# A change to a kernel

A Trainium2 kernel in raw Bass. Each change is traced through the code before it is run; then its result is given, and at the end why.

## The inputs

From the reference program:

~~~python
kernel_name = 'mk_prb_d1_jaxref_r8_7be27f'
_drawn_inputs = setup_inputs
def setup_inputs(seed: int=0):
    np.random.seed(seed)
    _w = jnp.asarray
    def _L0_attn_setup():
        import jax, jax.numpy as jnp
        import numpy as np
        N, L, D_IN, H, HD, D_OUT = (4, 256, 128, 16, 64, 128)
        DIM = H * HD
        key = jax.random.key(seed)
        ks = jax.random.split(key, 5)
        s_in = 1.0 / np.sqrt(D_IN)
        s_d = 1.0 / np.sqrt(DIM)
        return {'data': jax.random.normal(ks[0], (N, L, D_IN), jnp.float32), 'W_qkv': jax.random.uniform(ks[1], (D_IN, 3 * DIM), jnp.float32, -s_in, s_in), 'b_qkv': jax.random.uniform(ks[2], (3 * DIM,), jnp.float32, -s_in, s_in), 'W_out': jax.random.uniform(ks[3], (DIM, D_OUT), jnp.float32, -s_d, s_d), 'b_out': jax.random.uniform(ks[4], (D_OUT,), jnp.float32, -s_d, s_d)}
    _L0_attn_in = _L0_attn_setup()
    def _L0_ffn_setup():
        import jax, jax.numpy as jnp
        import numpy as np
        from jax import lax
        T, B, I, M, O = (32, 64, 128, 128, 128)
        def _xavier(key, shape):
            fan_out, fan_in = shape
            limit = float(np.sqrt(6.0 / (fan_in + fan_out)))
            return jax.random.uniform(key, shape, jnp.float32, -limit, limit)
        key = jax.random.key(seed)
        ks = jax.random.split(key, 9)
        x = jax.random.normal(ks[0], (T, B, I), jnp.float32)
        return {'x': x, 'wf': _xavier(ks[1], (M, I)), 'uf': _xavier(ks[2], (M, M)), 'bf': jnp.zeros((M,), jnp.float32), 'wi': _xavier(ks[3], (M, I)), 'ui': _xavier(ks[4], (M, M)), 'bi': jnp.zeros((M,), jnp.float32), 'wc': _xavier(ks[5], (M, I)), 'uc': _xavier(ks[6], (M, M)), 'bc': jnp.zeros((M,), jnp.float32), 'wo': _xavier(ks[7], (O, I)), 'uo': _xavier(ks[8], (O, M)), 'bo': jnp.zeros((O,), jnp.float32), 'in_c': jnp.zeros((M,), jnp.float32)}
    _L0_ffn_in = _L0_ffn_setup()
    _d = {'L0_attn_data': _L0_attn_in['data'], 'L0_attn_W_qkv': _L0_attn_in['W_qkv'], 'L0_attn_b_qkv': _L0_attn_in['b_qkv'], 'L0_attn_W_out': _L0_attn_in['W_out'], 'L0_attn_b_out': _L0_attn_in['b_out'], 'L0_ffn_wf': _L0_ffn_in['wf'], 'L0_ffn_uf': _L0_ffn_in['uf'], 'L0_ffn_bf': _L0_ffn_in['bf'], 'L0_ffn_wi': _L0_ffn_in['wi'], 'L0_ffn_ui': _L0_ffn_in['ui'], 'L0_ffn_bi': _L0_ffn_in['bi'], 'L0_ffn_wc': _L0_ffn_in['wc'], 'L0_ffn_uc': _L0_ffn_in['uc'], 'L0_ffn_bc': _L0_ffn_in['bc'], 'L0_ffn_wo': _L0_ffn_in['wo'], 'L0_ffn_uo': _L0_ffn_in['uo'], 'L0_ffn_bo': _L0_ffn_in['bo'], 'L0_ffn_in_c': _L0_ffn_in['in_c']}
    _x0 = _d['L0_attn_data']
    _d['L0_attn_data'] = jax.random.normal(jax.random.fold_in(jax.random.key(seed), 1), (8, 512, 128), dtype=_x0.dtype)
    del _x0
    return _d
def setup_inputs(seed=0):
    import zlib
    import numpy as np
    out = dict(_drawn_inputs(seed))
    spreads = {'L0_ffn_bf': (0.0, 0.736),
     'L0_ffn_bi': (0.0, 0.698),
     'L0_ffn_bc': (0.0, 0.1),
     'L0_ffn_bo': (0.0, 0.1),
     'L0_ffn_in_c': (0.0, 0.8)}
    factors = {'L0_attn_W_qkv': 3.775, 'L0_attn_b_out': 3.666}
    for name, (base, spread) in spreads.items():
        noise = np.random.default_rng([zlib.crc32(name.encode()), seed]).standard_normal(out[name].shape)
        drawn = base * np.exp(spread * noise) if base else spread * noise
        out[name] = jnp.asarray(drawn.astype(out[name].dtype))
    for name, factor in factors.items():
        out[name] = (out[name] * factor).astype(out[name].dtype)
    return out
~~~

## The kernel

This version passes the check below. Parts that the changes do not touch are left out, as marked.

~~~python
import concourse.bass as bass
from concourse import mybir
from contextlib import ExitStack
def build_block(nc, data, W_qkv, b_qkv, W_out, b_out, wf, uf, bf, wi, ui, bi, wc, uc, bc, wo, uo, bo, in_c, out):
    f32 = mybir.dt.float32
    f32r = mybir.dt.float32r
    ALU = mybir.AluOpType
    ACT = mybir.ActivationFunctionType
    AX = mybir.AxisListType
    P = 128
    N, L, D = data.shape
    DIM = W_qkv.shape[1] // 3
    PAIRS = DIM // P
    HD = P // 2
    TB = L // P
    SCALE = float(HD) ** -0.5
    EPS = 1e-5
    HALVES = 2
    STRETCHES = PAIRS // 2
    BIASES = 3 * PAIRS + 6
    B_V, B_OUT, B_F, B_I, B_C, B_O, IN_C = 2 * PAIRS, 3 * PAIRS, 25, 26, 27, 28, 29
    OWN = [slice(0, HD), slice(HD, P)]
    AUX = [slice(0, 1), slice(HD, HD + 1)]
    W_PARTS = (2, 0, 1)
# ... lines 25 to 28 left out
    with ctx:
        def sb(name, shape, dt=f32):
            return ctx.enter_context(nc.sbuf_tensor(name, shape, dt))
        def sem(name):
            return ctx.enter_context(nc.semaphore(name))
# ... lines 34 to 39 left out
        XH = sb("XH", [P, N, L], f32r)
        XL = sb("XL", [P, N, L], f32r)
        WH = sb("WH", [P, 3 * DIM], f32r)
        WL = sb("WL", [P, 3 * DIM], f32r)
        WO = sb("WO", [P, PAIRS, D])
        VALL = sb("VALL", [P, TB, DIM])
        XSH = sb("XSH", [P, L], f32r)
        XSL = sb("XSL", [P, L], f32r)
        QH = sb("QH", [P, 4, L], f32r)
        QL = sb("QL", [P, 4, L], f32r)
        KH = sb("KH", [P, 4, L], f32r)
        KL = sb("KL", [P, 4, L], f32r)
        MROW = sb("MROW", [P, 2, L], f32r)
        ONEROW = sb("ONEROW", [P, P], f32r)
        PSUMK = sb("PSUMK", [P, 2, 2, L])
        R16 = sb("R16", [P, L // 32])
        RD = sb("RD", [P, 2, L])
        AT = sb("AT", [P, PAIRS, L])
        OT = sb("OT", [P, L])
        TG = sb("TG", [P, L])
        RES = sb("RES", [P, TB, D])
        gwH = sb("gwH", [P, 8, P], f32r)
        gwL = sb("gwL", [P, 8, P], f32r)
        DH = sb("DH", [P, L], f32r)
        DL = sb("DL", [P, L], f32r)
        NM = sb("NM", [P, HD])
        TM = sb("TM", [4 * TB, P])
# ... lines 67 to 78 left out
        st = ctx.enter_context(nc.psum_tensor("st", [P, 2, 2, L], f32))
        mx = ctx.enter_context(nc.psum_tensor("mx", [P, 2, L], f32))
        pv = ctx.enter_context(nc.psum_tensor("pv", [P, L], f32))
        misc = ctx.enter_context(nc.psum_tensor("misc", [P, L], f32))
# ... lines 83 to 87 left out
        GATES = (0, 2, 1)
# ... lines 89 to 99 left out
        bn_part, bn_done, std_done, rstd_done, xn_done, xt_done, xh_done, xl_done = (
            sem("bn_part"), sem("bn_done"), sem("std_done"), sem("rstd_done"), sem("xn_done"), sem("xt_done"),
            sem("xh_done"), sem("xl_done"))
        wh_done, wl_done = sem("wh_done"), sem("wl_done")
        state_kept, v_half, p_half = sem("state_kept"), sem("v_half"), sem("p_half")
# ... lines 105 to 107 left out
        q_done, k_done, v_done, den_done, o_done, tr_done = (
            sem("q_done"), sem("k_done"), sem("v_done"), sem("den_done"), sem("o_done"), sem("tr_done"))
        st_done, mx_done, pv_done = sem("st_done"), sem("mx_done"), sem("pv_done")
        v_evac, q_hi, k_hi, exp_done, pv_evac, o_evac = (
            sem("v_evac"), sem("q_hi"), sem("k_hi"), sem("exp_done"),
            sem("pv_evac"), sem("o_evac"))
        q_lo, k_lo, red_done, max_turned, tm_done, den_used, r16_done, rd_done, out_done = (
            sem("q_lo"), sem("k_lo"), sem("red_done"), sem("max_turned"), sem("tm_done"), sem("den_used"), sem("r16_done"),
            sem("rd_done"), sem("out_done"))
        sum_part, sum_done, norm_done, last_norm = sem("sum_part"), sem("sum_done"), sem("norm_done"), sem("last_norm")
        d_m = sem("d_m")
        d_xs, d_res, out_rows = sem("d_xs"), sem("d_res"), sem("out_rows")
        def wait(eng, s, value):
            if not (isinstance(value, int) and value <= 0):
                eng.wait_ge(s, value)
        def placed(n, j):
            return (STRETCHES * n + j + 1) * 32
        def batches(eng, step):
            step(0, True, False)
            with eng.Fori(1, N - 1) as n:
                step(n, False, False)
            step(N - 1, False, True)
        block = ctx.enter_context(nc.Block())
        @block.sync
        def _(sp):
# ... lines 133 to 143 left out
            def stage_x(n):
                sp.wait_ge(xl_done, 1 if isinstance(n, int) and n == 0 else N)
                sp.dma_start(XSH[:, :].bitcast(f32), XH[:, n, :].bitcast(f32)).then_inc(d_xs, 16)
                sp.dma_start(XSL[:, :].bitcast(f32), XL[:, n, :].bitcast(f32)).then_inc(d_xs, 16)
            def place_max(n, j):
                sp.wait_ge(tm_done, STRETCHES * n + j + 1)
                sp.sem_inc(passed_sp, 1)
                for h in range(2):
                    sp.dma_start(MROW[AUX[h], :, :].bitcast(f32).rearrange("p a (b j) -> p (a b) j", j=P),
                                 TM[2 * TB * h:2 * TB * h + 2 * TB, :]).then_inc(d_m, 16)
            stage_x(0)
            sp.wait_ge(pads_set, 4)
            place_max(0, 0)
            def step(n, first, last):
                for j in range(STRETCHES):
                    if j == 0 and not first:
                        sp.wait_ge(state_lo, N + 1)
                        sp.dma_start(RES[:, :, :], data_t[:, n - 1, :, :]).then_inc(d_res, 16)
                    if j == 1 and not last:
                        sp.wait_ge(v_done, 8 * n + 8)
                        sp.wait_ge(q_done, 8 * n + 8)
                        sp.wait_ge(k_done, 8 * n + 8)
                        sp.sem_inc(passed_sp, 1)
                        stage_x(n + 1)
                    if not (last and j == 3):
                        place_max(n, j + 1)
                    if j == 1 and not first:
                        sp.wait_ge(out_done, n)
                        sp.sem_inc(passed_sp, 1)
                        sp.dma_start(out_t[:, n - 1, :, :], RES[:, :, :]).then_inc(out_rows, 16)
                    if j == 3 and not first:
                        sp.wait_ge(out_rows, 16 * n)
                        sp.sem_inc(passed_sp, 1)
# ... lines 177 to 182 left out
        def _(pool):
# ... lines 184 to 196 left out
            def lo_weights(order):
                i = W_PARTS[order]
                pool.wait_ge(wh_done, order + 1)
                nc.gpsimd.tensor_tensor(WL[:, i * DIM:(i + 1) * DIM], W_raw[:, i * DIM:(i + 1) * DIM],
                                        WH[:, i * DIM:(i + 1) * DIM], ALU.subtract).then_inc(wl_done, 1)
            for order in range(3):
                lo_weights(order)
            def normalise(t, s):
                pool.wait_ge(rd_done, t + 1)
                pool.wait_ge(pv_evac, t + 1)
                nc.gpsimd.tensor_tensor(AT[:, s % PAIRS, :], AT[:, s % PAIRS, :], RD[:, s % 2, :],
                                        ALU.mult).then_inc(norm_done, 1)
            def first_sum(t, s):
                pool.wait_ge(exp_done, 4 * t + 2)
                wait(pool, den_done, t - 1)
                e = probs[:, s % 2, :, :, :]
                nc.gpsimd.tensor_tensor(PSUMK[:, s % 2, :, :], e[:, :, 0, :], e[:, :, 1, :], ALU.add).then_inc(sum_part, 1)
            def second_sum(t, s):
                pool.wait_ge(exp_done, 4 * t + 3)
                pool.wait_ge(sum_part, 2 * t + 1)
                nc.gpsimd.tensor_tensor(PSUMK[:, s % 2, :, :], PSUMK[:, s % 2, :, :], probs[:, s % 2, :, 2, :],
                                        ALU.add).then_inc(sum_part, 1)
            def third_sum(t, s):
                pool.wait_ge(exp_done, 4 * t + 4)
                pool.wait_ge(sum_part, 2 * t + 2)
                nc.gpsimd.tensor_tensor(PSUMK[:, s % 2, :, :], PSUMK[:, s % 2, :, :], probs[:, s % 2, :, 3, :],
                                        ALU.add).then_inc(sum_done, 1)
            def step(n, first, last):
                for j in range(STRETCHES):
                    s, t = 2 * j, 8 * n + 2 * j
                    if not (first and j == 0):
                        normalise(t - 1, s - 1)
                    for k in range(2):
                        first_sum(t + k, s + k)
                        second_sum(t + k, s + k)
                        third_sum(t + k, s + k)
                    normalise(t, s)
            batches(pool, step)
        @block.scalar
        def _(act):
            act.wait_ge(bias_tr, 1)
            nc.scalar.copy(bcol[:, 0:BIASES], misc[:, 0:BIASES]).then_inc(bias_col, 1)
            def deviation(n0, n1):
                act.wait_ge(bn_done, TB * n1)
                act.wait_ge(eps_set, 1)
                nc.scalar.activation(std[:, n0:n1, :], mv[:, n0:n1, :, 1], ACT.Sqrt, bias=epst[:, :]).then_inc(std_done, 1)
            def hi_x(n):
                act.wait_ge(xt_done, n + 1)
                nc.scalar.copy(XH[:, n, :], x_banks[n]).then_inc(xh_done, 1)
            def hi_weights(order):
                i = W_PARTS[order]
                act.wait_ge(ld_W[i], 16)
                nc.scalar.copy(WH[:, i * DIM:(i + 1) * DIM], W_raw[:, i * DIM:(i + 1) * DIM]).then_inc(wh_done, 1)
            def tanh_gate(s, k):
                g = GATES[k]
                act.wait_ge(gate_done, 3 * s + k + 1)
                nc.scalar.activation(tg if g == 2 else gate_banks[k], gate_banks[k], ACT.Tanh,
                                     bias=bcol[:, B_C:B_C + 1] if g == 2 else bhalf[:, g:g + 1],
                                     scale=1.0 if g == 2 else 0.5).then_inc(t_done, 1)
            def hi_state(step, source=misc[:, :]):
                act.wait_ge(state_done, step + 1)
                nc.scalar.copy(DH[:, :], source).then_inc(state_hi, 1)
            def keep_state(s):
                act.wait_ge(state_done, s + 2)
                nc.scalar.copy(state, misc[:, :]).then_inc(state_kept, 1)
            def tanh_h(n):
                act.wait_ge(h_done, n + 1)
                nc.scalar.activation(OT[:, :], misc[:, :], ACT.Tanh, bias=bcol[:, B_O:B_O + 1]).then_inc(ht_done, 1)
            def hi_q(t, s, source):
                act.wait_ge(q_done, t + 1)
                wait(act, st_done, 4 * t - 12)
                nc.scalar.activation(QH[:, s % 4, :], source, ACT.Identity,
                                     bias=bcol[:, s % PAIRS:s % PAIRS + 1]).then_inc(q_hi, 1)
            def hi_k(t, s, source):
                act.wait_ge(k_done, t + 1)
                wait(act, st_done, 4 * t - 12)
                nc.scalar.activation(KH[:, s % 4, :], source, ACT.Identity,
                                     bias=bcol[:, PAIRS + s % PAIRS:PAIRS + s % PAIRS + 1]).then_inc(k_hi, 1)
            def evac_v(projected, half, tb, source):
                act.wait_ge(v_done, projected)
                nc.scalar.copy(VALL[:, tb, half * L:(half + 1) * L], source).then_inc(v_evac, 1)
            def evac_pv(n, t, s):
                act.wait_ge(pv_done, t + 1)
                if s == 0:
                    wait(act, o_done, n)
                nc.scalar.copy(AT[:, s % PAIRS, :], value_banks[s % 2]).then_inc(pv_evac, 1)
            def exps(t, s, u):
                act.wait_ge(st_done, 4 * t + u + 1)
                if u == 0:
                    wait(act, pv_done, t - 1)
                    wait(act, sum_done, t - 1)
                nc.scalar.activation(probs[:, s % 2, :, u, :], st[:, u % 2, :, :], ACT.Exp,
                                     scale=SCALE).then_inc(exp_done, 1)
            deviation(0, 2)
            hi_weights(0)
# ... lines 292 to 294 left out
            hi_weights(2)
            for tb in range(TB):
                evac_v(tb + 1, 0, tb, first_v[tb])
            deviation(2, N)
            for s in range(3):
                hi_q(s, s, first_q[s])
                hi_k(s, s, first_k[s])
            for n in range(2, N):
                hi_x(n)
                if n >= 6:
                    k = n - 6
                    act.wait_ge(gw_tr, k + 1)
                    nc.scalar.mul(gwH[:, 4 * k:4 * k + 4, :], w_banks[k].rearrange("p (w m) -> p w m", m=P),
                                  0.5 if k else 1.0).then_inc(gw_hi, 1)
            hi_q(3, 3, first_q[3])
            hi_k(3, 3, first_k[3])
# ... lines 311 to 314 left out
            def evac_values(t, j):
                for k in range(2):
                    evac_v(6 + t, 1 if j < 2 else 0, 2 * (j % 2) + k, value_banks[k])
            def recur(s):
                for k in range(3):
                    tanh_gate(s, k)
            def step(n, first, last):
                for j in range(STRETCHES):
                    s, t = 2 * j, 8 * n + 2 * j
                    ahead = not (last and j >= 2)
                    if not (first and j == 0):
                        evac_pv(n, t - 1, s - 1)
                    exps(t, s, 0)
                    exps(t, s, 1)
                    exps(t, s, 2)
                    if first:
                        evac_values(t, j)
                    exps(t, s, 3)
                    if first:
                        recur(s)
                    for u in range(TB):
                        exps(t + 1, s + 1, u)
                    if first:
                        keep_state(s)
                        hi_state(s + 1)
                    if ahead:
                        if not first:
                            evac_values(t, j)
                        for k in range(2):
                            hi_q(t + 4 + k, s + 4 + k, q_banks[k])
                            hi_k(t + 4 + k, s + 4 + k, k_banks[k])
                    if first:
                        recur(s + 1)
                    if j == 0 and not first:
                        tanh_h(n - 1)
                    if last and j == 3:
                        tanh_h(N - 1)
                    if first:
                        keep_state(s + 1)
                        hi_state(s + 2)
# ... lines 355 to 358 left out
        def _(dve):
            nc.vector.memset(epst[:, :], EPS).then_inc(eps_set, 1)
            def moments(m):
                for k in range(2):
                    n = 2 * m + k
                    for b in range(TB):
                        nc.vector.bn_stats(stats[:, n, b, :], x_all[:, n, b, :]).then_inc(bn_part, 1)
                for k in range(2):
                    n = 2 * m + k
                    for b in range(TB):
                        dve.wait_ge(bn_part, TB * n + b + 1)
                        nc.vector.bn_aggr(mv[:, n, b, :], stats[:, n, b, :]).then_inc(bn_done, 1)
            def inverse_deviation(count, n0, n1):
                dve.wait_ge(std_done, count)
                nc.vector.reciprocal(rstd[:, n0:n1, :], std[:, n0:n1, :]).then_inc(rstd_done, 1)
            def standardise(n):
                dve.wait_ge(rstd_done, 1 if n < 2 else 2)
                wait(dve, xt_done, n - 3)
                for b in range(TB):
                    nc.vector.tensor_scalar(xn[n % 4][:, b, :], x_all[:, n, b, :], mv[:, n, b, 0:1], rstd[:, n, b:b + 1],
                                            ALU.subtract, ALU.mult).then_inc(xn_done, 1)
            def lo_x(n):
                dve.wait_ge(xh_done, n + 1)
                nc.vector.tensor_tensor(XL[:, n, :], x_banks[n], XH[:, n, :], ALU.subtract).then_inc(xl_done, 1)
            def lo_state(step, source=misc[:, :]):
                dve.wait_ge(state_hi, step + 1)
                nc.vector.tensor_tensor(DL[:, :], source, DH[:, :], ALU.subtract).then_inc(state_lo, 1)
            def forget(s):
                dve.wait_ge(t_done, 3 * s + 1)
                wait(dve, state_kept, s)
                nc.vector.scalar_tensor_tensor(tf, gate_banks[0], 1.0, state, ALU.add, ALU.mult).then_inc(ab_done, 1)
            def admit(s):
                dve.wait_ge(t_done, 3 * s + 3)
                nc.vector.scalar_tensor_tensor(misc[:, :], misc[:, :], 1.0, tg, ALU.add, ALU.mult).then_inc(ab_done, 1)
            def update(s):
                dve.wait_ge(ab_done, 2 * s + 2)
                nc.vector.scalar_tensor_tensor(misc[:, :], tf, 0.5, misc[:, :], ALU.mult, ALU.add).then_inc(state_done, 1)
            def lo_k(t, s, source):
                dve.wait_ge(k_hi, t + 1)
                nc.vector.scalar_tensor_tensor(KL[:, s % 4, :], source,
                                               bcol[:, PAIRS + s % PAIRS:PAIRS + s % PAIRS + 1],
                                               KH[:, s % 4, :], ALU.add, ALU.subtract).then_inc(k_lo, 1)
            def lo_q(t, s, source):
                dve.wait_ge(q_hi, t + 1)
                nc.vector.scalar_tensor_tensor(QL[:, s % 4, :], source, bcol[:, s % PAIRS:s % PAIRS + 1],
                                               QH[:, s % 4, :], ALU.add, ALU.subtract).then_inc(q_lo, 1)
            def maxima(t, s, b, turned=0):
                wait(dve, max_turned, turned)
                dve.wait_ge(mx_done, 4 * t + b + 1)
                nc.vector.tensor_reduce(NM[:, 0:4 * TB].rearrange("p (h a b) -> p h a b", h=2, a=2)[:, :, s % 2, b],
                                        mx[:, :, :], AX.X, ALU.max, negate=True).then_inc(red_done, 1)
            def take_max(count):
                dve.wait_ge(max_turned, count + 1)
                wait(dve, d_m, 32 * count)
                nc.vector.tensor_copy(TM[:, :], mx[0:4 * TB, 0, 0:P]).then_inc(tm_done, 1)
            def divisors(t, s, source):
                r = RD[:, s % 2, :]
                dve.wait_ge(den_done, t + 1)
                wait(dve, norm_done, t - 1)
                nc.vector.transpose(r, source).then_inc(den_used, 1)
                dve.wait_ge(den_used, t + 1)
                nc.vector.reciprocal(R16[:, :], r.rearrange("p (c j) -> p c j", j=32)[:, :, 0]).then_inc(r16_done, 1)
                dve.wait_ge(r16_done, t + 1)
                nc.vector.transpose(r.rearrange("p (c j) -> p c j", j=32),
                                    R16[:, :].unsqueeze(2).to_broadcast([P, L // 32, 32])).then_inc(rd_done, 1)
            def join(n, last=False):
                dve.wait_ge(o_done, n + 1)
                dve.wait_ge(ht_done, n + 1)
                nc.vector.scalar_tensor_tensor(OT[:, :], (mx[:, 0, :] if last else mx[:, 1, :]), bfin[:, :], OT[:, :], ALU.add,
                                               ALU.add).then_inc(o_evac, 1)
            def finish(n):
                dve.wait_ge(tr_done, n + 1)
                dve.wait_ge(d_res, 16 * n + 16)
                nc.vector.tensor_tensor(RES[:, :, :], misc[:, :].rearrange("p (b d) -> p b d", d=D), RES[:, :, :],
                                        ALU.add).then_inc(out_done, 1)
            def lo_gates(k):
                dve.wait_ge(gw_hi, k + 1)
                nc.vector.scalar_tensor_tensor(gwL[:, 4 * k:4 * k + 4, :],
                                               w_banks[k].rearrange("p (w m) -> p w m", m=P), 0.5 if k else 1.0,
                                               gwH[:, 4 * k:4 * k + 4, :], ALU.mult, ALU.subtract).then_inc(gw_lo, 1)
            dve.wait_ge(ld_x0, 16)
# ... lines 440 to 478 left out
            lo_state(0, state)
            def step(n, first, last):
                for j in range(STRETCHES):
                    s, t = 2 * j, 8 * n + 2 * j
                    ahead = not (last and j >= 2)
                    coming = not (last and j == 3)
                    if coming:
                        maxima(t + 2, s + 2, 0, STRETCHES * n + j + 1)
                        for b in range(1, TB):
                            maxima(t + 2, s + 2, b)
                    if first:
                        forget(s)
                        admit(s)
                        update(s)
                    if coming:
                        for b in range(TB - 1):
                            maxima(t + 3, s + 3, b)
                    if first:
                        lo_state(s + 1)
                    if coming:
                        maxima(t + 3, s + 3, 3)
                    if ahead:
                        for k in range(2):
                            lo_q(t + 4 + k, s + 4 + k, q_banks[k])
                            lo_k(t + 4 + k, s + 4 + k, k_banks[k])
                    if first:
                        forget(s + 1)
                        admit(s + 1)
                    if j == 0 and not first:
                        join(n - 1)
                    if j == 1 and not first:
                        finish(n - 1)
                    if coming:
                        take_max(STRETCHES * n + j + 1)
                    if first:
                        update(s + 1)
                        lo_state(s + 2)
                    divisors(t, s, mx[:, 1, :])
                    divisors(t + 1, s + 1, mx[:, 0, :] if coming else st[:, 0, 0, :])
            batches(dve, step)
            dve.wait_ge(pv_done, 8 * N)
            dve.wait_ge(rd_done, 8 * N)
            nc.vector.tensor_tensor(AT[:, PAIRS - 1, :], misc[:, :], RD[:, 1, :], ALU.mult).then_inc(last_norm, 1)
            join(N - 1, True)
            finish(N - 1)
        @block.tensor
        def _(pe):
            def product(dst, terms):
                for i, (stationary, moving) in enumerate(terms):
                    last = nc.tensor.matmul(dst, stationary, moving, start=(i == 0), stop=(i == len(terms) - 1))
                return last
            pe.wait_ge(id1, 1)
            pe.wait_ge(ld_b, 16 * 7)
            nc.tensor.transpose(misc[:, 0:BIASES], brow[0:BIASES, :], ident[0:BIASES, 0:BIASES]).then_inc(bias_tr, 1)
            def turn_x(n):
                pe.wait_ge(xn_done, TB * n + TB)
                if n == 2:
                    pe.wait_ge(v_evac, TB)
                if n == 4:
                    pe.wait_ge(q_lo, 1)
                if n == 5:
                    pe.wait_ge(k_lo, 1)
                if n >= 6:
                    pe.wait_ge(xl_done, n - 3)
                for b in range(TB):
                    last = nc.tensor.transpose(x_banks[n][:, b * P:(b + 1) * P], xn[n % 4][:, b, :], ident[:, :])
                last.then_inc(xt_done, 1)
            def recurrence(g, n, done, at, dst=misc):
                for i, (stationary, moving) in enumerate([(gwH[:, g, :], XH[:, n, :]), (gwL[:, g, :], XH[:, n, :]),
                                                          (gwH[:, g, :], XL[:, n, :]), (gwH[:, 4 + g, :], DH[:, :]),
                                                          (gwL[:, 4 + g, :], DH[:, :]), (gwH[:, 4 + g, :], DL[:, :])]):
                    if i == 3:
                        pe.wait_ge(state_hi, at + 1)
                        pe.wait_ge(state_lo, at + 1)
                    last = nc.tensor.matmul(dst[:, :], stationary, moving, start=(i == 0), stop=(i == 5))
                last.then_inc(done, 1)
            def project(n, s, column, done, dst):
                nn = n + s // PAIRS
                c = slice(column + (s % PAIRS) * P, column + (s % PAIRS) * P + P)
                product(dst[:, :], [(WH[:, c], XH[:, nn, :]), (WL[:, c], XH[:, nn, :]),
                                     (WH[:, c], XL[:, nn, :])]).then_inc(done, 1)
            def pair_of_halves(groups, swap, done):
                for i in range(3):
                    for h in range(2):
                        dst, terms = groups[h ^ swap]
                        stationary, moving = terms[i]
                        last = nc.tensor.matmul(dst, stationary[OWN[h], :], moving[OWN[h], :], start=(swap == 0 and i == 0),
                                                stop=(swap == 1 and i == 2))
                        if i == 2:
                            last.then_inc(done[h ^ swap], 1)
            def project_pair(s, k, swap):
                groups = []
                for column, dst in ((0, q_banks[k]), (DIM, k_banks[k])):
                    c = slice(column + (s % PAIRS) * P, column + (s % PAIRS) * P + P)
                    groups.append((dst, [(WH[:, c], XSH), (WL[:, c], XSH), (WH[:, c], XSL)]))
                pair_of_halves(groups, swap, (q_done, k_done) if swap else (p_half, p_half))
            def project_values(half, tb, swap, n, j):
                if swap:
                    pe.wait_ge(v_half, 8 * n + 2 * j + 2)
                elif j == 2:
                    pe.wait_ge(d_xs, 32 * n + 64)
                c = slice(2 * DIM + half * L, 2 * DIM + (half + 1) * L)
                groups = []
                for k in range(2):
                    b = slice((tb + k) * P, (tb + k + 1) * P)
                    groups.append((value_banks[k], [(XSH[:, b], WH[:, c]), (XSL[:, b], WH[:, c]), (XSH[:, b], WL[:, c])]))
                pair_of_halves(groups, swap, (v_done, v_done) if swap else (v_half, v_half))
            def project_v(half, tb, hi=XSH, lo=XSL, dst=misc):
                c = slice(2 * DIM + half * L, 2 * DIM + (half + 1) * L)
                b = slice(tb * P, (tb + 1) * P)
                product(dst[:, :], [(hi[:, b], WH[:, c]), (lo[:, b], WH[:, c]),
                                    (hi[:, b], WL[:, c])]).then_inc(v_done, 1)
            def score_maxima(t, s, b):
                if b == 0:
                    pe.wait_ge(q_hi, t + 1)
                    pe.wait_ge(k_hi, t + 1)
                wait(pe, red_done, 4 * t + b)
                for h in range(2):
                    last = nc.tensor.matmul(mx[:, h, :], QH[OWN[h], s % 4, b * P:(b + 1) * P], KH[OWN[h], s % 4, :],
                                            start=True, stop=True)
                last.then_inc(mx_done, 1)
            def turn_max(t):
                pe.wait_ge(red_done, 4 * t + 8)
                nc.tensor.matmul(mx[0:HD, 0, 0:P], NM[:, :], ident[:, :], start=True, stop=True).then_inc(max_turned, 1)
            def scores(n, t, s, u, parts=range(4)):
                b = slice(u * P, (u + 1) * P)
                terms = ((KH, QH), (KH, QL), (KL, QH))
                if 0 in parts:
                    wait(pe, exp_done, 4 * t + u - 1)
                for i in parts:
                    if i < 3:
                        k, q = terms[i]
                        for h in range(2):
                            nc.tensor.matmul(st[:, u % 2, h, :], k[OWN[h], s % 4, b], q[OWN[h], s % 4, :],
                                             start=(i == 0), stop=False)
                    else:
                        if u == 0 and s % 2 == 0:
                            pe.wait_ge(d_m, placed(n, s // 2))
                        for h in range(2):
                            last = nc.tensor.matmul(st[:, u % 2, h, :], ONEROW[OWN[h], :], MROW[OWN[h], s % 2, :],
                                                    start=False, stop=True)
                        last.then_inc(st_done, 1)
            def values(n, t, s, blocks=range(TB)):
                for kb in blocks:
                    for h in range(2):
                        last = nc.tensor.matmul(value_banks[s % 2][OWN[h], :],
                                                VALL[:, kb, s * P + h * HD:s * P + (h + 1) * HD],
                                                probs[:, s % 2, h, kb, :], start=(kb == 0), stop=(kb == TB - 1))
                    if kb == TB - 1:
                        last.then_inc(pv_done, 1)
            def sums(t, s, dst):
                pe.wait_ge(sum_done, t + 1)
                for h in range(2):
                    last = nc.tensor.matmul(dst[OWN[h], :], ones[:, :], PSUMK[:, s % 2, h, :], start=True, stop=True)
                last.then_inc(den_done, 1)
            def project_out(dst, pairs=range(PAIRS)):
                for c in pairs:
                    last = nc.tensor.matmul(dst, WO[:, c, :], AT[:, c, :], start=(c == 0), stop=(c == PAIRS - 1))
                if c == PAIRS - 1:
                    last.then_inc(o_done, 1)
            def turn_out(n):
                pe.wait_ge(o_evac, n + 1)
                for b in range(TB):
                    last = nc.tensor.transpose(misc[:, b * P:(b + 1) * P], OT[:, b * P:(b + 1) * P], ident[:, :])
                last.then_inc(tr_done, 1)
            def turn_gates(k):
                pe.wait_ge(ld_w, 16 * 8)
                for i in range(4):
                    last = nc.tensor.transpose(w_banks[k][:, i * P:(i + 1) * P], w_raw[:, 4 * k + i, :], ident[:, :])
                last.then_inc(gw_tr, 1)
            turn_x(0)
            turn_x(1)
            pe.wait_ge(xl_done, 1)
            pe.wait_ge(wl_done, 1)
            for tb in range(TB):
                project_v(0, tb, XH[:, 0, :], XL[:, 0, :], first_v[tb])
            pe.wait_ge(bias_col, 1)
            for s in range(3):
                wait(pe, v_evac, 2 * s)
                if s == 2:
                    pe.wait_ge(xl_done, 2)
                pe.wait_ge(wl_done, 2)
                project(0, s, 0, q_done, first_q[s])
                pe.wait_ge(wl_done, 3)
                project(0, s, DIM, k_done, first_k[s])
            for n in range(2, 6):
                turn_x(n)
                if n == 4:
                    pe.wait_ge(ld_wo, 16)
                    pe.wait_ge(q_lo, 2)
                    for c in range(PAIRS):
                        last = nc.tensor.matmul(st[:, 0, 0, 0:1], WO[:, c, :], bcol[:, B_V + c:B_V + c + 1],
                                                start=(c == 0), stop=(c == PAIRS - 1))
                    last.then_inc(bias_fold, 1)
            pe.wait_ge(q_lo, 3)
            pe.wait_ge(k_lo, 3)
            for m in range(4):
                score_maxima(0, 0, m)
                if m < 2:
                    turn_x(6 + m)
                if m == 1:
                    turn_gates(0)
                    pe.wait_ge(bias_fin, 1)
                    turn_gates(1)
            pe.wait_ge(xl_done, 6)
            project(0, 3, 0, q_done, first_q[3])
            project(0, 3, DIM, k_done, first_k[3])
            for m in range(4):
                score_maxima(1, 1, m)
            pe.wait_ge(pads_nm, 1)
            turn_max(0)
            pe.wait_ge(ones_set, 1)
            pe.wait_ge(pads_set, 4)
            pe.wait_ge(d_xs, 32)
            pe.wait_ge(xl_done, N)
            pe.wait_ge(gw_lo, 2)
            def gates(s, evacuated):
                recurrence(0, s, gate_done, s, gate_banks[0])
                pe.wait_ge(red_done, evacuated)
                recurrence(2, s, gate_done, s, gate_banks[1])
                recurrence(1, s, gate_done, s, gate_banks[2])
            def step(n, first, last):
                for j in range(STRETCHES):
                    s, t = 2 * j, 8 * n + 2 * j
                    ahead = not (last and j >= 2)
                    coming = not (last and j == 3)
                    if coming:
                        pe.wait_ge(tm_done, STRETCHES * n + j + 1)
                        wait(pe, den_used, t)
                        score_maxima(t + 2, s + 2, 0)
                        pe.wait_ge(q_lo, t + 4)
                        pe.wait_ge(k_lo, t + 4)
                    scores(n, t, s, 0)
                    if first:
                        scores(n, t, s, 1, (0, 1, 2))
                        score_maxima(t + 2, s + 2, 1)
                        scores(n, t, s, 1, (3,))
                        wait(pe, pv_evac, t)
                        project_values(1 if j < 2 else 0, 2 * (j % 2), 0, n, j)
                        scores(n, t, s, 2, (0, 1))
                        score_maxima(t + 2, s + 2, 2)
                        scores(n, t, s, 2, (2, 3))
                        project_values(1 if j < 2 else 0, 2 * (j % 2), 1, n, j)
                        scores(n, t, s, 3, (0, 1))
                        score_maxima(t + 2, s + 2, 3)
                        scores(n, t, s, 3, (2, 3))
                        pe.wait_ge(v_evac, 6 + t)
                        gates(s, 4 * (t + 3))
                        scores(n, t + 1, s + 1, 0)
                        pe.wait_ge(t_done, 3 * s + 2)
                        score_maxima(t + 3, s + 3, 0)
                        scores(n, t + 1, s + 1, 1)
                        scores(n, t + 1, s + 1, 2)
                        scores(n, t + 1, s + 1, 3, (0, 1))
                        score_maxima(t + 3, s + 3, 1)
                        scores(n, t + 1, s + 1, 3, (2, 3))
                    else:
                        scores(n, t, s, 1)
                        if coming:
                            score_maxima(t + 2, s + 2, 1)
                        if ahead:
                            wait(pe, pv_evac, t)
                            project_values(1 if j < 2 else 0, 2 * (j % 2), 0, n, j)
                        scores(n, t, s, 2)
                        if coming:
                            score_maxima(t + 2, s + 2, 2)
                        scores(n, t, s, 3)
                        scores(n, t + 1, s + 1, 0, (0, 1))
                        if coming:
                            score_maxima(t + 2, s + 2, 3)
                        scores(n, t + 1, s + 1, 0, (2, 3))
                        scores(n, t + 1, s + 1, 1)
                        if coming:
                            score_maxima(t + 3, s + 3, 0)
                        scores(n, t + 1, s + 1, 2)
                        scores(n, t + 1, s + 1, 3, (0, 1, 2))
                        if coming:
                            score_maxima(t + 3, s + 3, 1)
                        scores(n, t + 1, s + 1, 3, (3,))
                        if ahead:
                            project_values(1 if j < 2 else 0, 2 * (j % 2), 1, n, j)
                    if ahead:
                        pe.wait_ge(exp_done, 4 * t + 7)
                        project_pair(s + 4, 0, 0)
                    if coming:
                        score_maxima(t + 3, s + 3, 2)
                    if ahead:
                        pe.wait_ge(exp_done, 4 * t + 8)
                        project_pair(s + 5, 1, 0)
                        pe.wait_ge(p_half, 4 * (STRETCHES * n + j) + 2)
                        project_pair(s + 4, 0, 1)
                        pe.wait_ge(p_half, 4 * (STRETCHES * n + j) + 4)
                        project_pair(s + 5, 1, 1)
                    if coming:
                        score_maxima(t + 3, s + 3, 3)
                    if first:
                        pe.wait_ge(ab_done, 2 * s + 2)
                        pe.wait_ge(state_kept, s + 1)
                        gates(s + 1, 4 * (t + 4))
                    if j == 0 and not first:
                        pe.wait_ge(v_evac, 6 + t)
                        recurrence(3, n - 1, h_done, N)
                        pe.wait_ge(red_done, 4 * (t + 4))
                        pe.wait_ge(norm_done, 8 * n)
                        project_out(mx[:, 1, :])
                    if j == 1 and not first:
                        pe.wait_ge(v_evac, 6 + t)
                        turn_out(n - 1)
                    if last and j == 3:
                        pe.wait_ge(pv_evac, t)
                        recurrence(3, N - 1, h_done, N)
                        pe.wait_ge(norm_done, 8 * N - 2)
                        project_out(mx[:, 0, :], range(PAIRS - 2))
                    if first:
                        pe.wait_ge(ab_done, 2 * s + 3)
                    elif ahead:
                        pe.wait_ge(v_evac, 6 + t)
                    else:
                        pe.wait_ge(pv_evac, t)
                    pe.wait_ge(exp_done, 4 * t + 4)
                    pe.wait_ge(v_evac, 8 * n + (4 if j < 2 else 8))
                    values(n, t, s, (0, 1))
                    if coming:
                        turn_max(t + 2)
                    values(n, t, s, (2, 3))
                    if first:
                        pe.wait_ge(t_done, 3 * s + 5)
                    elif j == 0:
                        pe.wait_ge(o_evac, n)
                    if coming:
                        pe.wait_ge(red_done, 4 * (t + 4))
                    sums(t, s, mx[:, 1, :])
                    if first:
                        pe.wait_ge(state_lo, s + 3)
                        pe.wait_ge(state_kept, s + 2)
                    elif j == 0:
                        pe.wait_ge(ht_done, n)
                    elif j == 1:
                        pe.wait_ge(out_done, n)
                    elif last and j == 3:
                        pe.wait_ge(ht_done, N)
                    pe.wait_ge(exp_done, 4 * t + 8)
                    if coming:
                        values(n, t + 1, s + 1, (0, 1))
                        pe.wait_ge(tm_done, STRETCHES * n + j + 2)
                        sums(t + 1, s + 1, mx[:, 0, :])
                        values(n, t + 1, s + 1, (2, 3))
                    else:
                        sums(t + 1, s + 1, st[:, 0, 0, :])
                        values(n, t + 1, s + 1)
# ... lines 829 to 834 left out
_INS = ['L0_attn_data', 'L0_attn_W_qkv', 'L0_attn_b_qkv', 'L0_attn_W_out', 'L0_attn_b_out', 'L0_ffn_wf', 'L0_ffn_uf',
        'L0_ffn_bf', 'L0_ffn_wi', 'L0_ffn_ui', 'L0_ffn_bi', 'L0_ffn_wc', 'L0_ffn_uc', 'L0_ffn_bc', 'L0_ffn_wo',
        'L0_ffn_uo', 'L0_ffn_bo', 'L0_ffn_in_c']
def kernel(**inputs):
# ... lines 839 to 844 left out
    for name in _INS:
        a = _np.ascontiguousarray(inputs[name])
        arrays[f"in_{name}_dram"] = a
        args.append(nc.dram_tensor(f"in_{name}_dram", a.shape, _mybir.dt.from_np(a.dtype), kind="ExternalInput").ap())
    shape = arrays["in_L0_attn_data_dram"].shape
    args.append(nc.dram_tensor("out_dram", shape, _mybir.dt.float32, kind="ExternalOutput").ap())
# ... lines 851 to 854 left out
~~~

## The check

Each version is built for the chip and then run in the instruction-level simulator with its race detector on. The run must end, and the outputs must be finite and agree with the reference within bounds. A version can fail by a data race, a semaphore race, a deadlock, NaN or inf, wrong values, a read of memory that it has not written, or a refusal by the build. The simulator fills memory that was never written with NaN and refuses most reads of bytes that still belong to an earlier tile.

## Change 1, to the kernel above

~~~diff
--- before.py
+++ after.py
@@ -557,32 +557,42 @@
                 c = slice(column + (s % PAIRS) * P, column + (s % PAIRS) * P + P)
                 product(dst[:, :], [(WH[:, c], XH[:, nn, :]), (WL[:, c], XH[:, nn, :]),
                                      (WH[:, c], XL[:, nn, :])]).then_inc(done, 1)
-            def pair_of_halves(groups, swap, done):
-                for i in range(3):
+            def pair_of_halves(groups, slots, halved, done):
+                for slot in slots:
+                    swap, i = slot // 3, slot % 3
                     for h in range(2):
                         dst, terms = groups[h ^ swap]
                         stationary, moving = terms[i]
-                        last = nc.tensor.matmul(dst, stationary[OWN[h], :], moving[OWN[h], :], start=(swap == 0 and i == 0),
-                                                stop=(swap == 1 and i == 2))
-                        if i == 2:
+                        last = nc.tensor.matmul(dst, stationary[OWN[h], :], moving[OWN[h], :], start=(slot == 0),
+                                                stop=(slot == 5))
+                        if slot == 2:
+                            last.then_inc(halved, 1)
+                        if slot == 5:
                             last.then_inc(done[h ^ swap], 1)
-            def project_pair(s, k, swap):
+            def project_pair(s, k, t, slots):
                 groups = []
                 for column, dst in ((0, q_banks[k]), (DIM, k_banks[k])):
                     c = slice(column + (s % PAIRS) * P, column + (s % PAIRS) * P + P)
                     groups.append((dst, [(WH[:, c], XSH), (WL[:, c], XSH), (WH[:, c], XSL)]))
-                pair_of_halves(groups, swap, (q_done, k_done) if swap else (p_half, p_half))
-            def project_values(half, tb, swap, n, j):
-                if swap:
-                    pe.wait_ge(v_half, 8 * n + 2 * j + 2)
-                elif j == 2:
-                    pe.wait_ge(d_xs, 32 * n + 64)
+                if 0 in slots:
+                    pe.wait_ge(exp_done, 4 * t + 7 + k)
+                if 3 in slots:
+                    pe.wait_ge(p_half, 2 * t + 2 + 2 * k)
+                pair_of_halves(groups, slots, p_half, (q_done, k_done))
+            def project_values(t, j, slots, staged):
+                half, tb = 1 if j < 2 else 0, 2 * (j % 2)
                 c = slice(2 * DIM + half * L, 2 * DIM + (half + 1) * L)
                 groups = []
                 for k in range(2):
                     b = slice((tb + k) * P, (tb + k + 1) * P)
                     groups.append((value_banks[k], [(XSH[:, b], WH[:, c]), (XSL[:, b], WH[:, c]), (XSH[:, b], WL[:, c])]))
-                pair_of_halves(groups, swap, (v_done, v_done) if swap else (v_half, v_half))
+                if 0 in slots:
+                    wait(pe, pv_evac, t)
+                    if j == 2:
+                        pe.wait_ge(d_xs, staged)
+                if 3 in slots:
+                    pe.wait_ge(v_half, t + 2)
+                pair_of_halves(groups, slots, v_half, (v_done, v_done))
             def project_v(half, tb, hi=XSH, lo=XSL, dst=misc):
                 c = slice(2 * DIM + half * L, 2 * DIM + (half + 1) * L)
                 b = slice(tb * P, (tb + 1) * P)
@@ -713,12 +723,11 @@
                         scores(n, t, s, 1, (0, 1, 2))
                         score_maxima(t + 2, s + 2, 1)
                         scores(n, t, s, 1, (3,))
-                        wait(pe, pv_evac, t)
-                        project_values(1 if j < 2 else 0, 2 * (j % 2), 0, n, j)
+                        project_values(t, j, (0, 1, 2), 64)
                         scores(n, t, s, 2, (0, 1))
                         score_maxima(t + 2, s + 2, 2)
                         scores(n, t, s, 2, (2, 3))
-                        project_values(1 if j < 2 else 0, 2 * (j % 2), 1, n, j)
+                        project_values(t, j, (3, 4, 5), 0)
                         scores(n, t, s, 3, (0, 1))
                         score_maxima(t + 2, s + 2, 3)
                         scores(n, t, s, 3, (2, 3))
@@ -733,42 +742,45 @@
                         score_maxima(t + 3, s + 3, 1)
                         scores(n, t + 1, s + 1, 3, (2, 3))
                     else:
+                        staged = 32 * n + 64
                         scores(n, t, s, 1)
                         if coming:
                             score_maxima(t + 2, s + 2, 1)
                         if ahead:
-                            wait(pe, pv_evac, t)
-                            project_values(1 if j < 2 else 0, 2 * (j % 2), 0, n, j)
+                            project_values(t, j, (0,), staged)
                         scores(n, t, s, 2)
+                        scores(n, t, s, 3, (0, 1))
                         if coming:
                             score_maxima(t + 2, s + 2, 2)
-                        scores(n, t, s, 3)
-                        scores(n, t + 1, s + 1, 0, (0, 1))
+                        if ahead:
+                            project_values(t, j, (1,), staged)
+                        scores(n, t, s, 3, (2, 3))
+                        scores(n, t + 1, s + 1, 0)
                         if coming:
                             score_maxima(t + 2, s + 2, 3)
-                        scores(n, t + 1, s + 1, 0, (2, 3))
+                        if ahead:
+                            project_values(t, j, (2,), staged)
                         scores(n, t + 1, s + 1, 1)
+                        scores(n, t + 1, s + 1, 2, (0, 1))
                         if coming:
                             score_maxima(t + 3, s + 3, 0)
-                        scores(n, t + 1, s + 1, 2)
-                        scores(n, t + 1, s + 1, 3, (0, 1, 2))
+                        scores(n, t + 1, s + 1, 2, (2, 3))
+                        if ahead:
+                            project_values(t, j, (3,), staged)
+                        scores(n, t + 1, s + 1, 3)
                         if coming:
                             score_maxima(t + 3, s + 3, 1)
-                        scores(n, t + 1, s + 1, 3, (3,))
-                        if ahead:
-                            project_values(1 if j < 2 else 0, 2 * (j % 2), 1, n, j)
                     if ahead:
-                        pe.wait_ge(exp_done, 4 * t + 7)
-                        project_pair(s + 4, 0, 0)
+                        project_pair(s + 4, 0, t, (0, 1, 2))
+                        if not first:
+                            project_values(t, j, (4, 5), 0)
+                        project_pair(s + 5, 1, t, (0, 1))
                     if coming:
                         score_maxima(t + 3, s + 3, 2)
                     if ahead:
-                        pe.wait_ge(exp_done, 4 * t + 8)
-                        project_pair(s + 5, 1, 0)
-                        pe.wait_ge(p_half, 4 * (STRETCHES * n + j) + 2)
-                        project_pair(s + 4, 0, 1)
-                        pe.wait_ge(p_half, 4 * (STRETCHES * n + j) + 4)
-                        project_pair(s + 5, 1, 1)
+                        project_pair(s + 5, 1, t, (2,))
+                        project_pair(s + 4, 0, t, (3, 4, 5))
+                        project_pair(s + 5, 1, t, (3, 4, 5))
                     if coming:
                         score_maxima(t + 3, s + 3, 3)
                     if first:
~~~

### Trace

1. Hunks in order.
 - `pair_of_halves(groups, slots, halved, done)`: six slots replace the swap/i pair. Touches start and stop flags, `v_half`/`p_half`, and `v_done`/`q_done`/`k_done`.
 - `project_pair(s, k, t, slots)`: the `exp_done` and `p_half` waits move inside.
 - `project_values(t, j, slots, staged)`: the `pv_evac` wait moves inside, beside the `d_xs` and `v_half` waits already there.
 - First branch: the same two halves, called as (0,1,2) and (3,4,5).
 - Other branch: value slots 0, 1, 2, 3 are spread between scores and maxima, and score parts are re-cut.
 - `ahead` block: pair 0 slots 0-2, value slots 4-5, pair 1 slots 0-1, a maximum, pair 1 slot 2, then both second halves.

2. Slot arithmetic. `swap, i = slot // 3, slot % 3` gives slots 0-2 as swap 0 with i 0-2, and slots 3-5 as swap 1 with i 0-2. `start=(slot == 0)` equals the old `swap == 0 and i == 0`; `stop=(slot == 5)` equals the old stop. At slot 2 both h trips run `last.then_inc(halved, 1)`, two increments, as before. At slot 5, h=0 increments `done[1]` and h=1 increments `done[0]`, as before. The flags and totals are the same.

3. Is every slot issued exactly once per stretch? When first, values get (0,1,2) and (3,4,5), and `if not first` suppresses (4,5). Otherwise (0,), (1,), (2,), (3,) and (4,5), all under `ahead`. Pair 0 gets (0,1,2) and (3,4,5); pair 1 gets (0,1), (2,) and (3,4,5). For n=N-1=7 and j>=2, `ahead` is false and none is issued. No term is dropped or doubled.

4. Wait numbers. Old `p_half` thresholds were 4*(4n+j)+2 and +4. With t=8n+2j the new 2t+2+2k is 16n+4j+2+2k. For n=0, j=0 this gives 2 and 4; for n=3, j=1 (t=26), 54 and 56 on both forms; for n=7, j=1 (t=58), 118 and 120. `v_half` t+2 equals 8n+2j+2. `exp_done` 4t+7+k gives the old 4t+7 and 4t+8. `staged` is 32n+64; the first branch passes 64 for n=0. The zero passed with slots 3-5 is never read, since the `d_xs` wait needs slot 0.

5. Do row tiles collide inside a value bank? Slots 0-2 write group 0 from rows 0-63 and group 1 from rows 64-127; slots 3-5 swap them. The Trainium skill's PSUM page says two TensorE writes from different row tiles into one bank and quadrant may not overlap. Before slot 3, `pe.wait_ge(v_half, t + 2)` requires both slot-2 matmuls to complete. Slots 4-5 use the same row tiles as slot 3, so splitting them off needs no further wait.

6. The same for the pairs. Pair 1's slot 2 now comes just before pair 0's slot 3. Pair 0 waits for 2t+2, reached by its own slot 2; pair 1 waits for 2t+4, reached by its slot 2, already issued. Neither waits for a later instruction. The definitions of `q_banks` and `k_banks` are left out (partly left out: kernel); the order of first halves is unchanged and each keeps its exp wait, so their reuse is guarded as before.

7. Value groups stay open longer in n>=1. Does anything clear their bits meanwhile? `first_mm` clears a bank's bits over the written quadrants. Between slot 0 and slots 4-5 PE issues scores into `st`, maxima into `mx`, and pair 0's first half, whose exp waits mark it as reusing score banks. Writers of `pv` and `misc` (`values`, `recurrence(3, ...)`, `turn_out`) come later; the first waits `v_evac, 6 + t`. Each bank is also a whole 512-column fp32 bank, shared with no other group. The partial sums survive.

8. Is the bank free at slot 0? `wait(pe, pv_evac, t)` remains under `0 in slots`, at the same place. It covers ScalarE's evacuation of t-1. At j=2, after the previous stretch, `misc` was also guarded by `out_done` before `values(t+1)`. Nothing reads the value banks until `v_done` reaches 6+t, now signalled after the first half of pair 0.

9. Staged input. For n=3, j=1, SP waits for `v_done`, `q_done` and `k_done` at 32 before `stage_x(4)` overwrites `XSH`/`XSL`. `v_done` is 6+26=32 after value slot 5; `q_done` is 4+28=32 after pair 1 slot 5. All readers are under those counts. At j=2, value slot 0 waits `d_xs` 160 = 5*32; later slots and pairs follow on PE's queue behind that wait. Fresh data is assured.

10. Re-cut scores in n>=1, example t=8. `scores(.., 3, (0,1))` waits exp_done 34, served by exps(8,1), which needs st_done 34, already issued. `scores(t+1, .., 0)` waits 35, exps(8,2). `scores(t+1, .., 2, (0,1))` waits 37: exps(9,0) needs st_done 37, pv_done 8 and sum_done 8, all issued in the earlier stretch or just before. `scores(t+1, .., 3)` waits 38. Each group's part 0 precedes 1, 2 and 3, and `st_done` still comes in order u=0..3. The alternate banks protect the open group.

11. Maxima order is t+2 b 0-3, then t+3 b 0-3. Waits `red_done` 4t'+b are met by VectorE, which at that point, for n>=1, runs only maxima in the same order. `KH`/`QH` for slots s+2 and s+3 are written in the previous stretch. Overwrite of slot s%4 by `hi_q(t+4)` waits st_done 4t+4 and q_done.

12. Could the earlier `exp_done` 4t+8 wait, now before `score_maxima(t+3, s+3, 2)`, deadlock? exps(t+1,3) needs st_done 4t+8, issued. In ScalarE order before it, for n=0, are `evac_values` (v_done 6+t, issued) and `recur(s)` (gate_done from `gates(s)`, issued, whose red_done 4(t+3) is met by maxima already sent). None depends on maximum 2 of t+3. Pool's sums, for sum_done t, depend on earlier exps and den_done. No cycle.

13. After the exps in n>=1, ScalarE does `evac_values` (v_done 6+t), then `hi_q`. PE issues value slots 4-5 before any pair slot 5, so v_done arrives first; PE's next wait on `v_evac` is after them. VectorE reaches `lo_q` only after `maxima(t+3, .., 3)`, and PE issues that maximum without needing q_lo. Progress holds. SP's waits are met in the same stretch.

14. Weighing: no fault is found. The riskiest access is value slot 3, a swapped row tile into banks whose first half is spread over the scores; `pe.wait_ge(v_half, t + 2)` closes it. The residual risk is the unseen bank aliases. The forecast is a pass.

Verdict before the run: it passes the check (chance of passing: 93 in 100).

### Result

The version passed the check. It also gave the right result on a Trainium2 chip.

## Why change 1 passed

A near version failed with a data race:

~~~text
RaceCondition: Single-core race (core 0)
READ(XSH) without proper synchronization with prior op WRITE(XSH) that updates d_xs to 48, but this READ only waited on d_xs >= 32. The prior op is SDMA packets on HWDGE queue of SP (qSPDynamicHW) engines 0,1,2,3,4,5,6,7,8,9,10,11,12,13,14,15 (#29 on engine 0).
Prior Instruction I-92 :  SP DMACopy wait:S[xl_done]>=8 out=[dt.float32@XSH_set:[[512, 128], [1, 512]]] in=[dt.float32@XH_set+512:[[4096, 128], [1, 512]]] queue=qSPDynamicHW mode=Copy oob_is_err=True cce_op=AluOpType.bypass single_packet=False ant_dge_precooked=False  update:S[d_xs]+=16
[cut]
~~~

From that version to this one:

~~~diff
--- before.py
+++ after.py
@@ -724,5 +724,5 @@
                         score_maxima(t + 2, s + 2, 1)
                         scores(n, t, s, 1, (3,))
-                        project_values(t, j, (0, 1, 2), 0)
+                        project_values(t, j, (0, 1, 2), 64)
                         scores(n, t, s, 2, (0, 1))
                         score_maxima(t + 2, s + 2, 2)
~~~

The most fragile place is the first branch at n=0, j=2. There the value projection turns to batch 1 and reads `XSH` and `XSL` just after SP refills them with `stage_x(1)`.

Each staging adds 32 to `d_xs`: `stage_x(0)` brings it to 32, and `stage_x(1)` to 64. The call `project_values(t, j, (0, 1, 2), 64)` makes `pe.wait_ge(d_xs, staged)` require 64, so both copies of both stagings have landed. SP issues no third staging before n=1, j=1, so no later copy can fill that count. The pairs' reads at j=2 come later on PE's queue, behind the same wait. For n>=1, `staged = 32 * n + 64` plays the same part.

The near version passed 0 there. PE was left with only `pe.wait_ge(d_xs, 32)` from before the loop. The message says this: the READ of `XSH` "only waited on d_xs >= 32", while the SP copy from `XH_set+512`, which is batch 1, "updates d_xs to 48". The printed part of the message does not name the reading instruction; it is likely a matmul of value slots 0 to 2 at j=2.

The rule comes from the message and from the Trainium skill's DMA page: data has landed only once the full increment has arrived.

The trace in hindsight. The forecast was right. Steps 4 and 9 decided it. Step 4 records that the first branch passes 64 for n=0, equal to 32n+64, and that the 0 beside slots 3 to 5 is never used. Step 9 counts the staging for n=3: `v_done` and `q_done` 32, `d_xs` 160. It does not run n=0, j=2, where the near version failed. Steps 6, 7 and 8 rest partly on the left-out definitions of `q_banks`, `k_banks` and `value_banks`. The pass settles the bank alias doubt for the checker, and the chip run gave the right result.

To carry over. When the threshold of a wait in a helper becomes an argument, evaluate that argument at every call that can reach the wait, here slot 0 at j=2 in both branches. Compare it with the full DMA increment of the refill that the read needs.
